# A change to a kernel

A Trainium2 kernel in raw Bass. Each change is traced through the code before it is run; then its result is given, and at the end why.

## The inputs

From the reference program:

~~~python
kernel_name = 'mk_audio_tower_d1_tok_audfeat256_r4_f00f58'
~~~

The reference program's inputs, by name, type and shape:

~~~text
x: float32 [8, 4, 750]
L0_tok_W1: float32 [64, 4]
L0_tok_b1: float32 [64]
L0_tok_W2: float32 [64, 64]
L0_tok_b2: float32 [64]
L0_tok_W3: float32 [64, 4]
L0_tok_b3: float32 [64]
L0_tok_W4: float32 [64, 64]
L0_tok_b4: float32 [64]
L0_attn_wqv_w: float32 [1536, 64]
L0_attn_wqv_b: float32 [1536]
L0_attn_wk: float32 [8, 64]
L0_attn_fanin_w: float32 [64, 64]
L0_attn_fanin_b: float32 [64]
L0_ffn_Wg: float32 [8, 64]
L0_ffn_bg: float32 [8]
L0_ffn_W1: float32 [8, 256, 64]
L0_ffn_b1: float32 [8, 256]
L0_ffn_W2: float32 [8, 64, 256]
L0_ffn_b2: float32 [8, 64]
~~~

## The kernel

This version passes the check below. Parts that the changes do not touch are left out, as marked.

~~~python
import concourse.bass as bass
from concourse import mybir
from contextlib import ExitStack
F32 = mybir.dt.float32
BF16 = mybir.dt.bfloat16
ALU = mybir.AluOpType
ACT = mybir.ActivationFunctionType
AX = mybir.AxisListType
B, DIMS, L, D = 8, 4, 750, 64
TOK = B * L
ROUNDS = 8
HALF = L // 2
CH = 125
NC = TOK // CH
NH = 8
HP = NH // 2
# ... lines 17 to 41 stand in the diff
NVC = TC // VCH
PRODUCTS = ((0, 0), (0, 1), (1, 0), (1, 1), (0, 2), (2, 0))
LOW = -3.0e38
# ... lines 45 to 65 stand in the diff
    def flat_ext(self, k, lo, hi):
        return self.ext[k][lo:hi, :, :, :, :].rearrange("p k h t r -> p (k h t r)")
# ... lines 68 to 93 stand in the diff
            cols = slice(head * D, head * D + D)
            for h in range(2):
                row = b * HALF + h * TC
                queue.dma_start(self.vf[g][32 * j:32 * j + 32, h * HBLK:(h + 1) * HBLK - 1, :],
                                scratch_v[bass.ds(row, 32 * (HBLK - 1)), cols]
                                .rearrange("(t p) d -> p t d", p=32)).then_inc(into, 16)
                queue.dma_start(self.vf[g][32 * j:32 * j + LBLK, (h + 1) * HBLK - 1, :],
# ... lines 101 to 107 stand in the diff
    with whole:
        def sbuf(ctx, name, shape, dt=F32):
            return ctx.enter_context(nc.sbuf_tensor(name, shape, dt))
        def psum(ctx, name, shape):
# ... lines 112 to 127 stand in the diff
        w4d = sbuf(ctx, "w4d", [128, D])
        w3b = sbuf(ctx, "w3b", [7, D])
        select32 = sbuf(ctx, "select32", [128, 128])
        ht = sbuf(ctx, "ht", [128, TC])
        avg = sbuf(ctx, "avg", [128, 128])
        ident = sbuf(ctx, "ident", [128, 128])
        w32 = sbuf(ctx, "w32", [128, 3 * NH * D])
        bq = sbuf(ctx, "bq", [128, HP])
# ... lines 136 to 147 stand in the diff
            x10 = sbuf(inner, "x10", [128, B // 2, HALF])
            x7 = at.flat_ext(0, 0, 7)[:, 0:TOK]
# ... lines 150 to 154 left out
            cleared = semaphore(inner, "cleared")
# ... lines 156 to 164 left out
            with nc.Block() as block:
# ... lines 166 to 184 left out
                def _(pool):
                    pool.memset(state[:, :, 0:1], 0.0).then_inc(zeroed, 1)
# ... lines 187 to 193 stand in the diff
                    pe.wait_ge(zeroed, 3)
                    def into(b, h, lo=0, hi=128):
# ... lines 196 to 262 left out
                def _(vec):
                    links = [0]
                    def link(ins):
                        links[0] += 1
                        ins.then_inc(chain, 1)
                        vec.wait_ge(chain, links[0])
# ... lines 269 to 290 left out
                    vec.tensor_tensor(wkr[:, :], wkc[:, :], wks[:, :], ALU.mult)
                    link(vec.tensor_scalar(wka[:, :], wka[:, :], TINY, None, ALU.max))
# ... lines 293 to 302 stand in the diff
                    vec.tensor_tensor(bqw[:, :], bq[:, :], wkr[:, :], ALU.mult).then_inc(signs_made, 1)
# ... lines 304 to 307 left out
        with ExitStack() as inner:
            cen = sbuf(inner, "cen", [128, TC])
            sq = sbuf(inner, "sq", [128, TC])
            std = sbuf(inner, "std", [CH, NCC, 2])
# ... lines 312 to 324 stand in the diff
            px = psum(inner, "px", [128, 512])
            py = psum(inner, "py", [128, 512])
# ... lines 327 to 330 left out
            std_made = semaphore(inner, "std_made")
# ... lines 332 to 336 left out
            signed_kept = semaphore(inner, "signed_kept")
            zero_set = semaphore(inner, "zero_set")
            ks_sum = semaphore(inner, "ks_sum")
            ks_kept = semaphore(inner, "ks_kept")
            part = semaphore(inner, "part")
# ... lines 342 to 349 left out
            def cols(c):
                return slice(c * EC, (c + 1) * EC)
# ... lines 352 to 357 left out
            def bank(c):
                return (px, py)[c % 2]
            NSTEP = 3 * (NQC - 1)
            rows_v = scratch_v.rearrange("(h c p) d -> c p h d", h=2, p=VCH)
            rows_ks = scratch_ks.rearrange("(h k) (b a t) -> k a h b t", k=3, b=B, a=2)
            with nc.Block() as block:
                @block.sync
                def _(sp):
                    for c in range(NVC):
                        if not on_act(c):
                            sp.wait_ge(v_made, 2 * c + 2)
# ... lines 369 to 381 stand in the diff
                def _(pe):
# ... lines 383 to 392 left out
                    def spread(c):
                        pe.wait_ge(rstd_made, c + 1)
                        for k in range(SUB):
                            for h in range(2):
                                mm = pe.matmul(px[64 * h:64 * h + 64, k * CH:(k + 1) * CH],
                                               rstd[:, SUB * c + k, h:h + 1].to_broadcast([CH, D]),
                                               ident[0:CH, 0:CH], start=True, stop=True)
                        mm.then_inc(spread_made, 1)
                    def sums(c):
                        if c == 0:
                            pe.wait_ge(x_made, NQC)
# ... lines 404 to 410 stand in the diff
                            (mean, var, spread)[u % 3](1 + u // 3)
# ... lines 412 to 422 left out
                    def v(k):
                        pe.wait_ge(x_made, -(-(k + 1) * VCH // EC))
                        for f in range(2):
                            if k:
                                pe.wait_ge(v_made, 2 * k - 1 + f)
                            for h in range(2):
                                mm = pe.matmul(pv[f][0:VCH, h, :], xt[64 * h:64 * h + 64, k * VCH:(k + 1) * VCH],
                                               w32[64 * h:64 * h + 64, (1 + f) * 512:(2 + f) * 512], start=True, stop=True)
                            mm.then_inc(v_sum, 1)
                    pe.wait_ge(eps_set, 3)
# ... lines 433 to 442 stand in the diff
                    spread(0)
                    pe.wait_ge(signed_kept, 2)
# ... lines 445 to 451 left out
                def _(pool):
                    pool.memset(eps[:, :], EPS).then_inc(eps_set, 1)
# ... lines 454 to 469 stand in the diff
                    pool.wait_ge(part, 1)
                    pool.tensor_tensor(ks32, ks32, kparts[0], ALU.subtract).then_inc(part, 1)
                    pool.wait_ge(part, 2)
                    pool.tensor_copy(kparts[1], ks32).then_inc(part, 1)
                    pool.wait_ge(part, 3)
                    pool.tensor_tensor(ks32, ks32, kparts[1], ALU.subtract).then_inc(part, 1)
# ... lines 476 to 482 stand in the diff
                        act.wait_ge(cen_made, c + 1)
                        act.activation(sq[:, cols(c)], cen[:, cols(c)], ACT.Square).then_inc(sq_made, 1)
                    def root(c):
                        act.wait_ge(var_sum, c + 1)
                        act.activation(std[:, SUB * c:SUB * c + SUB, :], py[0:CH, 0:2 * SUB].rearrange("p (k a) -> p k a", a=2),
# ... lines 488 to 494 stand in the diff
                        if u < NSTEP and u % 3 == 1:
# ... lines 496 to 510 left out
                    def first_pair(part):
# ... lines 512 to 519 left out
                        at.load_part(part, act, 0, 0, 0, scratch_x, scratch_qk, scratch_ks, scratch_v)
# ... lines 521 to 529 stand in the diff
                        for n in queries_of(k):
# ... lines 531 to 538 left out
                def _(vec):
# ... lines 540 to 562 left out
                    for k in range(NVC):
# ... lines 564 to 582 stand in the diff
        sums_made = semaphore(ctx, "sums_made")
        bank_set = semaphore(ctx, "bank_set")
        ex_made = semaphore(ctx, "ex_made")
        z_made = semaphore(ctx, "z_made")
        rz_made = semaphore(ctx, "rz_made")
        a_made = semaphore(ctx, "a_made")
        ext_made = semaphore(ctx, "ext_made")
# ... lines 590 to 601 stand in the diff
            return buf.rearrange("p j c -> p (j c)")
        with nc.Block() as block:
            @block.sync
            def _(sp):
                sp.sem_inc(group_done, NG)
                sp.sem_inc(ex_made, 1)
                sp.sem_inc(a_made, 1)
                sp.sem_inc(o_kept, 1)
                for k in range(NQS):
# ... lines 611 to 616 stand in the diff
                    for part in range(NPARTS):
# ... lines 618 to 625 left out
            def _(pe):
                def back(T, g, t, b):
                    pe.wait_ge(a_made, T + 3)
                    if t == 0:
# ... lines 630 to 649 stand in the diff
                def sums(g, b):
                    pe.wait_ge(pair_in[g], b * (16 * NLOADS) + 16 * NLOADS)
# ... lines 652 to 658 stand in the diff
                    bank = sc[t % 2]
                    pe.wait_ge(bank_set, T + 1)
# ... lines 661 to 692 stand in the diff
# ... lines 693 to 701 left out
            def _(act):
                def finish(par, done):
                    act.wait_ge(ring_free, done)
                    act.activation(ex[par][:, :].rearrange("p (h c) -> p h c", h=2)[:, :, 0:HALF], sc[par][:, :, 0:HALF],
                                   ACT.Exp, scale=-2.0 / D ** 0.5,
                                   accum_out=zsum[:, par:par + 1]).then_inc(ex_made, 1)
# ... lines 708 to 735 stand in the diff
                def invert(T, par):
                    vec.wait_ge(z_made, T + 2)
                    vec.reciprocal(rz[:, par:par + 1], rz[:, par:par + 1]).then_inc(rz_made, 1)
                def scale(T, par):
                    vec.wait_ge(rz_made, T + 2)
                    vec.tensor_scalar(ex[par][:, :], ex[par][:, :], rz[:, par:par + 1], None,
                                      ALU.mult).then_inc(a_made, 1)
                def turn(T, n, g, t):
                    vec.wait_ge(a_made, T + 3)
# ... lines 745 to 750 stand in the diff
                                  ex[t % 2][:, :]).then_inc(ext_made, 1)
                def keep(n, g, slot):
                    vec.wait_ge(group_done, n * NG + 4)
# ... lines 754 to 758 left out
                def pair(b, g):
                    n = b * 2 + g
                    vec.wait_ge(pair_in[g], b * (16 * NLOADS) + 16 * NLOADS)
                    vec.wait_ge(halves_made, n + 1)
# ... lines 763 to 776 stand in the diff
                                invert(T, par)
                            if due(A_AT, i, t):
                                scale(T, par)
                            if due(EXT_AT, i, t):
                                if t:
                                    turn(T, n, g, t - 1)
                                else:
# ... lines 784 to 790 stand in the diff
                T = NPAIR * NT - 1
                add_one(T, 1)
                invert(T, 1)
# ... lines 794 to 802 stand in the diff
# ... lines 803 to 810 left out
        fbc = sbuf(ctx, "fbc", [128, 1])
# ... lines 812 to 817 left out
        cen = sbuf(ctx, "cen_d", [128, EC])
        sq = sbuf(ctx, "sq_d", [128, EC])
# ... lines 820 to 826 left out
        part = [sbuf(ctx, f"part{k}", [128, EC]) for k in range(2)]
        acc = [sbuf(ctx, f"sum{k}", [128, EC]) for k in range(2)]
# ... lines 829 to 832 left out
        px = psum(ctx, "px_d", [128, 512])
        py = psum(ctx, "py_d", [128, 512])
# ... lines 835 to 843 left out
        h_made = semaphore(ctx, "h_made")
# ... lines 845 to 848 left out
        std_made = semaphore(ctx, "std_made_d")
# ... lines 850 to 865 left out
        relu_made = semaphore(ctx, "relu_made")
# ... lines 867 to 877 left out
        def cols(c):
            return slice(c * EC, (c + 1) * EC)
        with nc.Block() as block:
            @block.sync
            def _(sp):
# ... lines 883 to 888 stand in the diff
                sp.dma_start(first_of[:, :], A["first"].partition_broadcast(CH)).then_inc(w_gate, 16)
                sp.dma_start(w1t[:, :], A["w1t"]).then_inc(w_up, 16)
                sp.dma_start(b1c[:, :], A["b1c"]).then_inc(w_up, 16)
                sp.dma_start(pick32[:, :, :].rearrange("p e m -> p (e m)"), A["pick"]).then_inc(w_down, 16)
# ... lines 893 to 1085 left out
            @block.vector
# ... lines 1087 to 1093 stand in the diff
                    vec.wait_ge(chain, links[0])
                def gated(c):
                    vec.wait_ge(sg_made, c + 1)
# ... lines 1097 to 1103 stand in the diff
                    vec.tensor_tensor(cen[:, :], h2[:, cols(c)], px[:, 0:EC], ALU.subtract).then_inc(cen_made, 1)
# ... lines 1105 to 1110 left out
                def rows(buf):
                    return buf[:, :, :, :].rearrange("p c a e -> p (c a) e")
# ... lines 1113 to 1142 left out
                def add(n):
# ... lines 1144 to 1155 left out
                    else:
                        vec.wait_ge(y_added, n)
                        x = vec.tensor_tensor(acc[c % 2][:, :], acc[c % 2][:, :], part[n % 2][:, :], ALU.add)
# ... lines 1159 to 1164 stand in the diff
                    gated(c)
# ... lines 1166 to 1190 left out
def arrange(inputs):
# ... lines 1192 to 1202 left out
    both = np.concatenate([xf, xr, ones[0:2]])
    x10, w1b = np.zeros((128, B // 2, HALF), f), np.zeros((128, 2, 128), f)
    for k in range(4):
        w1b[32 * k:32 * k + 10, 0] = straight
        w1b[32 * k:32 * k + 10, 1] = np.roll(straight, D, axis=1)
        for p in range(B // 2):
            x10[32 * k:32 * k + 10, p] = both[:, p * 2 * L + k * HALF:p * 2 * L + (k + 1) * HALF]
# ... lines 1210 to 1217 stand in the diff
        half = slice(D * h, D * h + D)
# ... lines 1219 to 1226 left out
    return {
        "x10": x10.reshape(128, B // 2 * HALF), "x7": np.concatenate([xf, ones]),
        "w1b": w1b.reshape(128, 256), "w2d": np.concatenate([w2, w2]),
        "w4d": np.concatenate([w4, w4]), "w3b": np.concatenate([w3, b3, b4, b4]),
# ... lines 1231 to 1237 stand in the diff
        "w1t": np.concatenate([W1.transpose(2, 0, 1).reshape(D, NE * HID)] * 2),
# ... lines 1239 to 1256 left out
~~~

## The check

Each version is built for the chip and then run in the instruction-level simulator with its race detector on. The run must end, and the outputs must be finite and agree with the reference within bounds. A version can fail by a data race, a semaphore race, a deadlock, NaN or inf, wrong values, a read of memory that it has not written, or a refusal by the build. The simulator fills memory that was never written with NaN and refuses most reads of bytes that still belong to an earlier tile.

## Change 1, to the kernel above

~~~diff
--- before.py
+++ after.py
@@ -17,25 +17,28 @@
 NE, HID = 8, 256
 EPS = 1e-5
 HALF_NH = NH // 2
-ROWS = 16
-NT = -(-HALF // ROWS)
-LROWS = HALF - ROWS * (NT - 1)
+QUADS = 8
+QUARTER = HALF - HALF // 2
+NT = -(-QUARTER // QUADS)
+LQUADS = QUARTER - QUADS * (NT - 1)
+PART = D // 2
+COLS = 2 * QUARTER
 GROUP = 8
 NG = NT // GROUP
 HBLK = -(-HALF // 32)
 HPAD = 32 * HBLK
 NBLK = 2 * HBLK
 LBLK = HALF - 32 * (HBLK - 1)
-RING = 6
+RING = 5
 ACT_NUM, ACT_DEN = 7, 16
-WIN = 2 * ROWS + ROWS - 1
+WIN = 32 + QUADS - 1
 TINY = 2.0 ** -60
 TC = B * HALF
 EC = 500
 NQC = TC // EC
 NCC = TC // CH
 SUB = EC // CH
-NLOADS = 2 + 4 + 4 * HALF_NH + 4 * HALF_NH
+NLOADS = 1 + 4 + 16 + 8 * HALF_NH + 4 * HALF_NH
 NPARTS = 1 + 2 * HALF_NH
 NQS, NVS = HALF_NH, 3
 VCH = 120
@@ -45,21 +48,37 @@
 def reversed_half(buf, b):
     a = buf[64:128, b, L - 1:L]
     return bass.AP(a.tensor, a.offset, [list(a.ap[0]), [-HALF, 2], [-1, HALF]])
-def on_scalar(k):
+def on_scalar(i, part):
+    k = 2 * i + part
     return (k + 1) * ACT_NUM // ACT_DEN > k * ACT_NUM // ACT_DEN
-def made_before(k, scalar):
-    return sum(on_scalar(j) == scalar for j in range(k))
+def quads(t):
+    return LQUADS if t == NT - 1 else QUADS
+def merged(t):
+    return True
+def steps(t):
+    one = [(0, 2)] if merged(t) else [(0, 0), (0, 1)]
+    return one + [(i, part) for i in range(1, quads(t)) for part in range(2)]
+def scalar_step(i, part):
+    return part < 2 and on_scalar(i, part)
+def first_step(t):
+    return sum(len(steps(u)) for u in range(t))
+def made_before(t, k, scalar):
+    return sum(scalar_step(*step) == scalar for u in range(t) for step in steps(u)) \
+        + sum(scalar_step(*step) == scalar for step in steps(t)[:k])
+STEPS = first_step(NT)
+TURN = -(-STEPS // RING) * RING
 class Attention:
     def __init__(self, ctx, sbuf, semaphore):
-        self.qx = [sbuf(ctx, f"qx{k}", [128, HALF_NH, L]) for k in range(2)]
-        self.xs = [sbuf(ctx, f"xs{k}", [128, 2, HALF]) for k in range(2)]
-        self.ksum = [sbuf(ctx, f"ksum{k}", [128, L], BF16) for k in range(2)]
+        self.qx = [sbuf(ctx, f"qx{k}", [128, 2, HALF_NH, L]) for k in range(2)]
+        self.xs = [sbuf(ctx, f"xs{k}", [128, 2, 2, QUARTER]) for k in range(2)]
+        self.ksum = sbuf(ctx, "ksum", [128, L], BF16)
         self.vb = [sbuf(ctx, f"vb{k}", [128, NT, D]) for k in range(2)]
         self.vf = [sbuf(ctx, f"vf{k}", [128, NBLK, D]) for k in range(2)]
         self.ex = [sbuf(ctx, f"ex{k}", [128, 32 * NBLK]) for k in range(2)]
-        self.ext = [sbuf(ctx, f"ext{k}", [128, NBLK, 2, GROUP, ROWS]) for k in range(2)]
+        self.ext = [sbuf(ctx, f"ext{k}", [128, NBLK, 4, GROUP, QUADS]) for k in range(2)]
         self.pair_in = [semaphore(ctx, f"pair_in{k}") for k in range(2)]
         self.xs_stored = semaphore(ctx, "xs_stored")
+        self.h_stored = semaphore(ctx, "h_stored")
         self.ks_stored = semaphore(ctx, "ks_stored")
         self.q_stored = [semaphore(ctx, f"q_stored{k}") for k in range(NQS)]
         self.v_stored = [semaphore(ctx, f"v_stored{k}") for k in range(NVS)]
@@ -68,26 +87,34 @@
     def load_part(self, part, queue, n, b, g, scratch_x, scratch_qk, scratch_ks, scratch_v):
         into = self.pair_in[g]
         if part == 0:
-            queue.dma_start(self.ksum[g][0:3 * HALF_NH, :], scratch_ks[3 * HALF_NH * g:3 * HALF_NH * (g + 1),
-                                                                       bass.ds(b * L, L)]).then_inc(into, 16)
-            queue.dma_start(self.xs[g][:, 0, :], scratch_x[:, bass.ds(b, 1), :].rearrange("p o c -> p (o c)")).then_inc(into, 16)
-            for dup in range(2):
-                for k in range(2):
-                    queue.dma_start(self.qx[g][64 * dup:64 * dup + 64, k:HALF_NH:2, :],
-                                    scratch_qk[bass.ds(n * 2, 2), 64 * k:64 * k + 64, :]
-                                    .rearrange("o p c -> p o c")).then_inc(into, 16)
+            queue.dma_start(self.ksum[0:6 * HALF_NH, :], scratch_ks[6 * HALF_NH * g:6 * HALF_NH * (g + 1),
+                                                                    bass.ds(b * L, L)]).then_inc(into, 16)
+            for h in range(2):
+                for a in range(2):
+                    p0 = 32 * (2 * h + a)
+                    queue.dma_start(self.xs[g][p0:p0 + 32, 0, :, 0:QUARTER - a],
+                                    scratch_x[64 * h:64 * h + 64, bass.ds(b, 1), QUARTER * a:QUARTER * a + QUARTER - a]
+                                    .rearrange("(k w) o c -> w k (o c)", k=2)).then_inc(into, 16)
+            for part_w in range(2):
+                for dup in range(4):
+                    for k in range(2):
+                        row = 64 * k + PART * part_w
+                        queue.dma_start(self.qx[g][32 * dup:32 * dup + 32, part_w, k:HALF_NH:2, :],
+                                        scratch_qk[bass.ds(n * 2, 2), row:row + PART, :]
+                                        .rearrange("o p c -> p o c")).then_inc(into, 16)
         elif part <= HALF_NH:
             j = part - 1
             head = HALF_NH * g + j
             cols = slice(NH * D + head * D, NH * D + head * D + D)
             for h in range(2):
-                row = b * HALF + h * TC
-                p0 = 32 * j + ROWS * h
-                queue.dma_start(self.vb[g][p0:p0 + ROWS, 0:NT - 1, :],
-                                scratch_v[bass.ds(row, ROWS * (NT - 1)), cols]
-                                .rearrange("(t p) d -> p t d", p=ROWS)).then_inc(into, 16)
-                queue.dma_start(self.vb[g][p0:p0 + LROWS, NT - 1, :],
-                                scratch_v[bass.ds(row + ROWS * (NT - 1), LROWS), cols]).then_inc(into, 16)
+                for a in range(2):
+                    row = b * HALF + h * TC + QUARTER * a
+                    p0 = 32 * j + QUADS * (2 * h + a)
+                    queue.dma_start(self.vb[g][p0:p0 + QUADS, 0:NT - 1, :],
+                                    scratch_v[bass.ds(row, QUADS * (NT - 1)), cols]
+                                    .rearrange("(t p) d -> p t d", p=QUADS)).then_inc(into, 16)
+                    queue.dma_start(self.vb[g][p0:p0 + LQUADS - a, NT - 1, :],
+                                    scratch_v[bass.ds(row + QUADS * (NT - 1), LQUADS - a), cols]).then_inc(into, 16)
         else:
             j = part - 1 - HALF_NH
             head = HALF_NH * g + j
@@ -101,7 +128,8 @@
                                 scratch_v[bass.ds(row + 32 * (HBLK - 1), LBLK), cols]).then_inc(into, 16)
 def build(nc, A, out):
     scratch_qk = nc.dram_tensor("scratch_qk", (B * HP, 128, L), F32, kind="Internal").ap()
-    scratch_ks = nc.dram_tensor("scratch_ks", (NH * 3, TOK), BF16, kind="Internal").ap()
+    scratch_h = nc.dram_tensor("scratch_h", (128, TC), F32, kind="Internal").ap()
+    scratch_ks = nc.dram_tensor("scratch_ks", (2 * NH * 3, TOK), BF16, kind="Internal").ap()
     scratch_x = nc.dram_tensor("scratch_x", (128, B, HALF), F32, kind="Internal").ap()
     scratch_v = nc.dram_tensor("scratch_v", (TOK, 2 * NH * D), F32, kind="Internal").ap()
     whole = ExitStack()
@@ -112,16 +140,16 @@
             return ctx.enter_context(nc.psum_tensor(name, shape, F32))
         def semaphore(ctx, name):
             return ctx.enter_context(nc.semaphore(name))
-        hx = sbuf(whole, "hx", [128, B, HALF])
         oacc = sbuf(whole, "oacc", [128, 1 + B, HALF])
-        window = sbuf(whole, "window", [128, NH, WIN])
+        window = sbuf(whole, "window", [128, 2, NH, WIN])
+        ratio = sbuf(whole, "ratio", [128, NH])
         select = sbuf(whole, "select", [128, 128], BF16)
         with ExitStack() as middle:
             at = Attention(middle, sbuf, semaphore)
-            phase_tokens(nc, A, sbuf, psum, semaphore, at, hx, oacc, window, select, scratch_x, scratch_qk, scratch_ks, scratch_v)
-            phase_attend(nc, sbuf, psum, semaphore, at, oacc, window, select, scratch_x, scratch_qk, scratch_ks, scratch_v)
-        phase_feed(nc, A, out, sbuf, psum, semaphore, hx, oacc)
-def phase_tokens(nc, A, sbuf, psum, semaphore, at, hx, oacc, window, select, scratch_x, scratch_qk, scratch_ks, scratch_v):
+            phase_tokens(nc, A, sbuf, psum, semaphore, at, oacc, window, ratio, select, scratch_h, scratch_x, scratch_qk, scratch_ks, scratch_v)
+            phase_attend(nc, sbuf, psum, semaphore, at, oacc, window, ratio, select, scratch_x, scratch_qk, scratch_ks, scratch_v)
+        phase_feed(nc, A, out, sbuf, psum, semaphore, scratch_h, oacc)
+def phase_tokens(nc, A, sbuf, psum, semaphore, at, oacc, window, ratio, select, scratch_h, scratch_x, scratch_qk, scratch_ks, scratch_v):
     with ExitStack() as ctx:
         w1b = sbuf(ctx, "w1b", [128, 2, 128])
         w2d = sbuf(ctx, "w2d", [128, D])
@@ -136,12 +164,12 @@
         bqw = sbuf(ctx, "bqw", [128, HP])
         bv = sbuf(ctx, "bv", [128, 2 * NH * D])
         wkc = sbuf(ctx, "wkc", [128, HP])
-        wkd = sbuf(ctx, "wkd", [128, NH])
-        wka = sbuf(ctx, "wka", [128, NH])
+        wkd = sbuf(ctx, "wkd", [128, 2 * NH])
+        wka = sbuf(ctx, "wka", [128, 2 * NH])
         wks = sbuf(ctx, "wks", [128, HP])
         wkr = sbuf(ctx, "wkr", [128, HP])
         wqr = sbuf(ctx, "wqr", [128, HP, 2, D])
-        signs = sbuf(ctx, "signs", [128, HP, 2, NH])
+        signs = sbuf(ctx, "signs", [128, HP, 2, 2 * NH])
         weights = semaphore(ctx, "weights")
         signs_made = semaphore(ctx, "signs_made")
         with ExitStack() as inner:
@@ -187,7 +215,7 @@
                     pool.memset(last[:, :, 1:2], 0.0).then_inc(zeroed, 1)
                     pool.memset(last[:, :, L:L + 1], 0.0).then_inc(zeroed, 1)
                     pool.memset(signs[:, :, :, :], 0.0).then_inc(cleared, 1)
-                    pool.memset(window[:, :, :], 0.0).then_inc(cleared, 1)
+                    pool.memset(window[:, :, :, :], 0.0).then_inc(cleared, 1)
                 @block.tensor
                 def _(pe):
                     pe.wait_ge(loaded, 16 * NLOAD)
@@ -293,10 +321,15 @@
                     for a in range(2):
                         diag = signs[:, :, a, :]
                         for p in range(HP):
-                            vec.tensor_copy(diag[0:64, p, 2 * p:2 * p + 1], wks[0:64, p:p + 1])
-                            vec.tensor_copy(diag[64:128, p, 2 * p + 1:2 * p + 2], wks[64:128, p:p + 1])
-                    vec.tensor_copy(window[0:64, :, ROWS - 1], wka[0:64, :])
-                    vec.tensor_copy(window[64:128, :, 2 * ROWS - 1], wka[64:128, :])
+                            for k in range(4):
+                                head, lo = 2 * p + k // 2, PART * k
+                                at_k = 2 * HALF_NH * (head // HALF_NH) + HALF_NH * (k % 2) + head % HALF_NH
+                                vec.tensor_copy(diag[lo:lo + PART, p, at_k:at_k + 1], wks[lo:lo + PART, p:p + 1])
+                    for k in range(4):
+                        vec.tensor_copy(window[32 * k:32 * k + 32, :, :, QUADS - 1 + QUADS * k],
+                                        wka[32 * k:32 * k + 32, :].rearrange("p (a n) -> p a n", a=2))
+                    link(vec.reciprocal(ratio[:, :], wka[:, NH:2 * NH]))
+                    vec.tensor_tensor(ratio[:, :], ratio[:, :], wka[:, 0:NH], ALU.mult)
                     link(vec.tensor_scalar(wkr[:, :], wkr[:, :], TINY, None, ALU.max))
                     link(vec.reciprocal(wkr[:, :], wkr[:, :]))
                     link(vec.tensor_tensor(wkr[:, :], wkr[:, :], wks[:, :], ALU.mult))
@@ -312,13 +345,15 @@
             rstd = sbuf(inner, "rstd", [CH, NCC, 2])
             eps = sbuf(inner, "eps", [128, 1])
             hsum = sbuf(inner, "hsum", [128, 2])
-            xt = sbuf(inner, "xt", [128, TC])
-            wqs = sbuf(inner, "wqs", [128, 2, NH])
-            bqs = sbuf(inner, "bqs", [2 * NH, 1])
-            ks32 = cen[0:2 * NH, :]
-            kparts = [sq[0:2 * NH, k * TC // 2:(k + 1) * TC // 2].bitcast(BF16) for k in range(2)]
-            kparts.append(cen[64:64 + 2 * NH, 0:TC // 2].bitcast(BF16))
-            qs = [at.qx[1][:, k, :] for k in range(NQS)]
+            xt = oacc[:, 1:, :].rearrange("p b l -> p (b l)")
+            hx = at.flat_ext(1, 0, 128)[:, 0:TC]
+            h_made = semaphore(inner, "h_made")
+            wqs = sbuf(inner, "wqs", [128, 2, 2 * NH])
+            bqs = sbuf(inner, "bqs", [4 * NH, 1])
+            ks32 = cen[0:4 * NH, :]
+            kparts = [sq[0:4 * NH, k * TC // 2:(k + 1) * TC // 2].bitcast(BF16) for k in range(2)]
+            kparts.append(cen[64:64 + 4 * NH, 0:TC // 2].bitcast(BF16))
+            qs = [at.qx[1][:, 0, k, :] for k in range(NQS)]
             vs = [at.flat_ext(0, 0, VCH)[:, k * 2048:(k + 1) * 2048].rearrange("p (h c) -> p h c", h=2) for k in range(NVS)]
             pq = psum(inner, "pq", [128, 2, 512])
             pv = [psum(inner, f"pv{k}", [128, 2, 512]) for k in range(2)]
@@ -369,13 +404,15 @@
                             sp.dma_start(rows_v[c], vs[c % NVS]).then_inc(v_stored[c % NVS], 16)
                         if c == 11:
                             sp.wait_ge(x_made, NQC)
-                            sp.dma_start(scratch_x, xt[:, :].rearrange("p (b l) -> p b l", b=B)).then_inc(xs_stored, 16)
+                            sp.dma_start(scratch_x, xt.rearrange("p (b l) -> p b l", b=B)).then_inc(xs_stored, 16)
                         if c in (14, 15, 16):
                             k = c - 14
                             sp.wait_ge(part, (1, 3, 5)[k])
                             for a in range(2):
-                                sp.dma_start(rows_ks[k, a], kparts[k][NH * a:NH * a + NH, :]
+                                sp.dma_start(rows_ks[k, a], kparts[k][2 * NH * a:2 * NH * a + 2 * NH, :]
                                              .rearrange("h (b t) -> h b t", b=B)).then_inc(ks_stored, 16)
+                    sp.wait_ge(h_made, 1)
+                    sp.dma_start(scratch_h, hx).then_inc(at.h_stored, 16)
                     sp.wait_ge(xs_stored, 16)
                     sp.wait_ge(ks_stored, 96)
                 @block.tensor
@@ -404,7 +441,7 @@
                             pe.wait_ge(std_made, NQC)
                         if c >= 2:
                             pe.wait_ge(ks_kept, c - 1)
-                        pe.matmul(bank(c)[0:2 * NH, 0:EC], wqs[:, :, :].rearrange("p a h -> p (a h)"), xt[:, cols(c)],
+                        pe.matmul(bank(c)[0:4 * NH, 0:EC], wqs[:, :, :].rearrange("p a h -> p (a h)"), xt[:, cols(c)],
                                   start=True, stop=True).then_inc(ks_sum, 1)
                     def step(u):
                         if u < NSTEP:
@@ -433,10 +470,10 @@
                     mean(0)
                     pe.wait_ge(signs_made, 1)
                     for p in range(HP):
-                        pe.matmul(pq[:, 0, 0:NH], wqr[:, p, :, :].rearrange("p a d -> p (a d)"), signs[:, p, 0, :],
+                        pe.matmul(pq[:, 0, 0:2 * NH], wqr[:, p, :, :].rearrange("p a d -> p (a d)"), signs[:, p, 0, :],
                                   start=(p == 0), stop=(p == HP - 1))
                     for p in range(HP):
-                        mm = pe.matmul(pq[0:2 * NH, 1, 0:1], signs[:, p, :, :].rearrange("p a h -> p (a h)"), bq[:, p:p + 1],
+                        mm = pe.matmul(pq[0:4 * NH, 1, 0:1], signs[:, p, :, :].rearrange("p a h -> p (a h)"), bq[:, p:p + 1],
                                        start=(p == 0), stop=(p == HP - 1))
                     mm.then_inc(signed, 1)
                     var(0)
@@ -454,16 +491,17 @@
                     pool.tensor_copy(hsum[:, 0:1], avg[:, 0:1]).then_inc(eps_set, 1)
                     pool.tensor_copy(hsum[:, 1:2], avg[:, 127:128]).then_inc(eps_set, 1)
                     pool.memset(wqs[:, :, :], 0.0).then_inc(zero_set, 1)
-                    pool.memset(at.ksum[0][:, :], 0.0)
+                    pool.memset(at.ksum[:, :], 0.0)
+                    pool.memset(at.xs[0][:, :, :, :], 0.0)
                     pool.memset(at.vb[0][:, NT - 1, :], 0.0)
                     pool.memset(at.vf[0][:, HBLK - 1, :], 0.0)
                     pool.memset(at.vf[0][:, NBLK - 1, :], 0.0).then_inc(prepared, 1)
-                    pool.memset(at.ksum[1][:, :], 0.0)
+                    pool.memset(at.xs[1][:, :, :, :], 0.0)
                     pool.memset(at.vb[1][:, :, :], 0.0)
                     pool.memset(at.vf[1][:, :, :], 0.0)
                     pool.memset(at.ex[0][:, :], 0.0)
                     pool.memset(at.ex[1][:, :], 0.0)
-                    pool.memset(at.ext[1][:, :, :, :, :], 0.0)
+                    pool.memset(at.flat_ext(1, 0, 128)[:, TC:], 0.0)
                     pool.memset(oacc[:, 0, :], 0.0)
                     pool.wait_ge(ks_kept, NQC)
                     pool.tensor_copy(kparts[0], ks32).then_inc(part, 1)
@@ -476,7 +514,7 @@
                     pool.wait_ge(part, 4)
                     pool.tensor_copy(kparts[2], ks32).then_inc(part, 1)
                     pool.wait_ge(part, 5)
-                    pool.tensor_tensor(hx[:, :, :].rearrange("p b l -> p (b l)"), ht[:, :], xt[:, :], ALU.add)
+                    pool.tensor_tensor(hx, ht[:, :], xt, ALU.add).then_inc(h_made, 1)
                 @block.scalar
                 def _(act):
                     def square(c):
@@ -488,7 +526,7 @@
                                        ACT.Sqrt, bias=eps[0:CH, :]).then_inc(std_made, 1)
                     def sums(c):
                         act.wait_ge(ks_sum, c + 1)
-                        act.activation(ks32[:, cols(c)], bank(c)[0:2 * NH, 0:EC], ACT.Identity, bias=bqs[:, :]).then_inc(ks_kept, 1)
+                        act.activation(ks32[:, cols(c)], bank(c)[0:4 * NH, 0:EC], ACT.Identity, bias=bqs[:, :]).then_inc(ks_kept, 1)
                     def step(u):
                         if u < NSTEP and u % 3 == 0:
                             square(1 + u // 3)
@@ -521,9 +559,9 @@
                     square(0)
                     act.wait_ge(signed, 1)
                     act.wait_ge(zero_set, 1)
-                    act.copy(bqs[:, :], pq[0:2 * NH, 1, 0:1])
-                    act.copy(wqs[0:64, 0, :], pq[0:64, 0, 0:NH]).then_inc(signed_kept, 1)
-                    act.copy(wqs[64:128, 1, :], pq[64:128, 0, 0:NH]).then_inc(signed_kept, 1)
+                    act.copy(bqs[:, :], pq[0:4 * NH, 1, 0:1])
+                    act.copy(wqs[0:64, 0, :], pq[0:64, 0, 0:2 * NH]).then_inc(signed_kept, 1)
+                    act.copy(wqs[64:128, 1, :], pq[64:128, 0, 0:2 * NH]).then_inc(signed_kept, 1)
                     act.wait_ge(eps_set, 3)
                     root(0)
                     for k in range(NVC):
@@ -564,19 +602,22 @@
                         step(2 * k)
                         v(k)
                         step(2 * k + 1)
-def phase_attend(nc, sbuf, psum, semaphore, at, oacc, window, select, scratch_x, scratch_qk, scratch_ks, scratch_v):
+def phase_attend(nc, sbuf, psum, semaphore, at, oacc, window, ratio, select, scratch_x, scratch_qk, scratch_ks, scratch_v):
     with ExitStack() as ctx:
         ring = sbuf(ctx, "ring", [128, RING, HALF_NH, L])
         qx, xs, ksum, vb, vf, ex, ext = at.qx, at.xs, at.ksum, at.vb, at.vf, at.ex, at.ext
         pair_in = at.pair_in
         zsum = sbuf(ctx, "zsum", [128, 2])
         rz = sbuf(ctx, "rz", [128, 2])
+        kx = sbuf(ctx, "kx", [128, 2, NT])
         zero = oacc[0:8, 0, :]
         sc = [psum(ctx, f"sc{k}", [128, 2, 512]) for k in range(2)]
         acc = [psum(ctx, f"acc{k}", [128, 512]) for k in range(2)]
         kept = psum(ctx, "kept", [128, 2, 512])
         turn_c = semaphore(ctx, "turn_c")
         halves_made = semaphore(ctx, "halves_made")
+        low_made = semaphore(ctx, "low_made")
+        kx_made = semaphore(ctx, "kx_made")
         made_vec = semaphore(ctx, "made_vec")
         made_act = semaphore(ctx, "made_act")
         ring_free = semaphore(ctx, "ring_free")
@@ -590,12 +631,16 @@
         group_done = semaphore(ctx, "group_done")
         o_kept = semaphore(ctx, "o_kept")
         NPAIR = 2 * B
-        NA = made_before(HALF, True)
-        NV = HALF - NA
+        NA = made_before(NT - 1, STEPS, True)
+        NV = STEPS - NA
+        NM = sum(merged(t) for t in range(NT))
+        KX = 400
         EXP_AT, FILL_AT, Z_AT, RZ_AT, A_AT, EXT_AT, KEEP_AT = 6, 8, 9, 10, 12, 14, 15
         BACK_AT, FORWARD_AT = 2, 5
         def rows(t):
-            return LROWS if t == NT - 1 else ROWS
+            return len(steps(t))
+        def merges_before(t):
+            return sum(merged(u) for u in range(t))
         def due(place, i, t):
             return i == min(place, rows(t) - 1)
         def flat(buf):
@@ -611,6 +656,7 @@
                     sp.wait_ge(at.q_stored[k], 16 * len(range(k, B * HP, NQS)))
                 for k in range(NVS):
                     sp.wait_ge(at.v_stored[k], 16 * len(range(k, NVC, NVS)))
+                sp.wait_ge(at.h_stored, 16)
                 def load(n, b, g):
                     sp.wait_ge(group_done, n * NG + 1)
                     sp.sem_inc(turn_c, 1)
@@ -630,20 +676,21 @@
                         pe.wait_ge(o_kept, b * 2 + (g + 1))
                     for u in range(4):
                         h, w0 = u // 2, 32 * (u % 2)
-                        pe.matmul(acc[g][32 * u:32 * u + 32, 0:HALF], vb[g][:, t, w0:w0 + 32],
-                                  ex[t % 2][:, h * HPAD:h * HPAD + HALF],
+                        pe.matmul(acc[g][32 * u:32 * u + 32, 0:COLS], vb[g][:, t, w0:w0 + 32],
+                                  ex[t % 2][:, h * HPAD:h * HPAD + COLS],
                                   start=(t == 0), stop=False, skip_group_check=True)
                 def forward(T, g, q, part, parts):
                     if part == 0:
                         pe.wait_ge(ext_made, T + 2)
-                    cols = min(GROUP * ROWS, HALF - q * GROUP * ROWS)
+                    lo = q * GROUP * QUADS
+                    cols = min(GROUP * QUADS, QUARTER - lo)
                     buf = ext[(NG * g + q) % 2]
                     for k in range(part * NBLK // parts, (part + 1) * NBLK // parts):
                         for u in range(4):
                             h, w0 = u // 2, 32 * (u % 2)
-                            mm = pe.matmul(acc[g][32 * u:32 * u + 32, GROUP * ROWS * q:GROUP * ROWS * q + cols],
+                            mm = pe.matmul(acc[g][32 * u:32 * u + 32, 0:COLS].rearrange("p (a c) -> p a c", a=2)[:, :, lo:lo + cols],
                                            vf[g][:, k, w0:w0 + 32],
-                                           buf[:, k, h, :, :].rearrange("p t r -> p (t r)")[:, 0:cols],
+                                           buf[:, k, 2 * h:2 * h + 2, :, :].rearrange("p a t r -> p a (t r)")[:, :, 0:cols],
                                            start=False, stop=(q == NG - 1 and k == NBLK - 1), skip_group_check=True)
                     if part == parts - 1:
                         mm.then_inc(group_done, 1)
@@ -652,7 +699,13 @@
                     for h in range(2):
                         for j in range(HALF_NH):
                             mm = pe.matmul(kept[32 * j:32 * j + 32, h, 0:HALF], select[:, 32 * j:32 * j + 32],
-                                           ksum[g][:, h * HALF:(h + 1) * HALF], start=True, stop=True)
+                                           ksum[:, h * HALF:(h + 1) * HALF], start=True, stop=True)
+                    for j in range(HALF_NH):
+                        for part in range(2):
+                            mm = pe.matmul(kept[32 * j:32 * j + 32, 0, KX:KX + NT],
+                                           window[:, part, HALF_NH * g + j, QUADS - 1:QUADS + 31],
+                                           xs[g][:, 0, part, 0:QUARTER:QUADS], start=(part == 0), stop=(part == 1),
+                                           skip_group_check=True)
                     mm.then_inc(sums_made, 1)
                 def tile(n, g, t, b):
                     T = n * NT + t
@@ -661,32 +714,31 @@
                     if t == NT - 1:
                         pe.wait_ge(bank_set, (n + 1) * NT)
                         sums(1 - g, b + g)
-                    for i in range(rows(t)):
-                        k = ROWS * t + i
-                        if on_scalar(k):
-                            pe.wait_ge(made_act, n * NA + made_before(k + 1, True))
+                    for i, (quad, part) in enumerate(steps(t)):
+                        if scalar_step(quad, part):
+                            pe.wait_ge(made_act, n * NA + made_before(t, i + 1, True))
                         else:
-                            pe.wait_ge(made_vec, n * NV + made_before(k + 1, False))
-                        slot = (HALF * g + k) % RING
+                            pe.wait_ge(made_vec, n * NV + made_before(t, i + 1, False))
+                        slot = (first_step(t) + i) % RING
                         for h in range(2):
                             for j in range(HALF_NH):
                                 mm = pe.matmul(bank[32 * j:32 * j + 32, h, 0:HALF],
-                                               window[:, HALF_NH * g + j, ROWS - 1 - i:3 * ROWS - 1 - i],
+                                               window[:, min(part, 1), HALF_NH * g + j, QUADS - 1 - quad:QUADS + 31 - quad],
                                                ring[:, slot, j, h * HALF:(h + 1) * HALF],
                                                start=False, stop=(i == rows(t) - 1), skip_group_check=True)
-                        mm.then_inc(ring_free, 1)
+                        mm.then_inc(ring_free, 1 if t < NT - 1 or i < rows(t) - 1 else 1 + TURN - STEPS)
                         if i == BACK_AT:
                             if t >= 2:
                                 back(T - 2, g, t - 2, b)
                             else:
                                 back(T - 2, 1 - g, NT - 2 + t, b)
                         if i == FORWARD_AT and t % GROUP:
-                            part = t % GROUP - 1
                             if t >= GROUP:
-                                forward(n * NT + (t // GROUP * GROUP - 1), g, t // GROUP - 1, part, GROUP - 1)
+                                forward(n * NT + (t // GROUP * GROUP - 1), g, t // GROUP - 1, t % GROUP - 1, GROUP - 1)
                             else:
-                                forward(n * NT - 1, 1 - g, NG - 1, part, GROUP - 1)
+                                forward(n * NT - 1, 1 - g, NG - 1, t % GROUP - 1, GROUP - 1)
                 pe.matmul(acc[1][:, 0:HALF], zero[:, 0:128], zero[:, 0:HALF], start=True, stop=False, skip_group_check=True)
+                pe.matmul(acc[1][:, HALF:COLS], zero[:, 0:128], zero[:, 0:COLS - HALF], start=True, stop=False, skip_group_check=True)
                 for h in range(2):
                     mm = pe.matmul(sc[1][:, h, 0:HALF], zero[:, 0:128], zero[:, 0:HALF], start=True, stop=True)
                 mm.then_inc(ring_free, RING)
@@ -708,28 +760,46 @@
                 def pair(b, g):
                     n = b * 2 + g
                     act.wait_ge(pair_in[g], b * (16 * NLOADS) + 16 * NLOADS)
-                    act.mul(xs[g][:, 1, :], xs[g][:, 0, :], -0.5).then_inc(halves_made, 1)
+                    act.mul(xs[g][:, 1, :, :], xs[g][:, 0, :, :], -0.5).then_inc(halves_made, 1)
                     act.wait_ge(halves_made, n + 1)
                     for t in range(NT):
-                        for i in range(rows(t)):
-                            k = ROWS * t + i
-                            if on_scalar(k):
-                                act.wait_ge(ring_free, n * HALF + (k + 1))
-                                act.activation(flat(ring[:, (HALF * g + k) % RING, :, :]), flat(qx[g][:, :, :]), ACT.Abs,
-                                               bias=xs[g][:, 1, k:k + 1], scale=0.5).then_inc(made_act, 1)
+                        for i, (quad, part) in enumerate(steps(t)):
+                            k = first_step(t) + i
+                            c = QUADS * t + quad
+                            if scalar_step(quad, part):
+                                act.wait_ge(ring_free, n * TURN + (k + 1))
+                                act.activation(flat(ring[:, k % RING, :, :]), flat(qx[g][:, part, :, :]), ACT.Abs,
+                                               bias=xs[g][:, 1, part, c:c + 1], scale=0.5).then_inc(made_act, 1)
                             if due(EXP_AT, i, t):
-                                finish((t + 1) % 2, n * HALF + (ROWS * t + RING))
+                                finish((t + 1) % 2, n * TURN + (first_step(t) + RING))
                 with act.Fori(0, B) as b:
                     pair(b, 0)
                     pair(b, 1)
-                act.wait_ge(ring_free, NPAIR * HALF + RING)
-                finish((NT - 1) % 2, NPAIR * HALF + RING)
+                act.wait_ge(ring_free, NPAIR * TURN + RING)
+                finish((NT - 1) % 2, NPAIR * TURN + RING)
             @block.vector
             def _(vec):
-                def fill(n, par, pair, tiles):
-                    vec.wait_ge(sums_made, n + pair)
-                    vec.wait_ge(ex_made, n * NT + tiles)
-                    vec.tensor_copy(sc[par][:, :, 0:HALF], kept[:, :, 0:HALF]).then_inc(bank_set, 1)
+                def key_sums(pairs, g):
+                    vec.wait_ge(sums_made, pairs)
+                    vec.tensor_scalar(kx[:, g, :], kept[:, 0, KX:KX + NT], -0.5, None, ALU.mult).then_inc(kx_made, 1)
+                def fill(pairs, g, t, done):
+                    par = t % 2
+                    vec.wait_ge(kx_made, pairs)
+                    vec.wait_ge(ex_made, done)
+                    if merged(t):
+                        vec.tensor_scalar(sc[par][:, :, 0:HALF], kept[:, :, 0:HALF], kx[:, g, t:t + 1], None,
+                                          ALU.add).then_inc(bank_set, 1)
+                    else:
+                        vec.tensor_copy(sc[par][:, :, 0:HALF], kept[:, :, 0:HALF]).then_inc(bank_set, 1)
+                def both(n, g, t):
+                    slot = first_step(t) % RING
+                    c = QUADS * t
+                    for j in range(HALF_NH):
+                        vec.tensor_scalar(ring[:, slot, j, :], qx[g][:, 0, j, :], xs[g][:, 0, 0, c:c + 1],
+                                          ratio[:, HALF_NH * g + j:HALF_NH * g + j + 1], ALU.max, ALU.mult).then_inc(low_made, 1)
+                    vec.wait_ge(low_made, n * (HALF_NH * NM) + HALF_NH * (merges_before(t) + 1))
+                    vec.scalar_tensor_tensor(flat(ring[:, slot, :, :]), flat(qx[g][:, 1, :, :]), xs[g][:, 0, 1, c:c + 1],
+                                             flat(ring[:, slot, :, :]), ALU.max, ALU.add).then_inc(made_vec, 1)
                 def add_one(T, par):
                     vec.wait_ge(ex_made, T + 3)
                     vec.tensor_scalar(rz[:, par:par + 1], zsum[:, par:par + 1], 1.0, None, ALU.add).then_inc(z_made, 1)
@@ -745,6 +815,7 @@
                     if t == 0 and g == 0:
                         for k in range(NVS):
                             vec.wait_ge(at.v_stored[k], 16 * len(range(k, NVC, NVS)))
+                        vec.wait_ge(at.h_stored, 16)
                     if t % GROUP == 0:
                         vec.wait_ge(group_done, n * NG + (t // GROUP + 3))
                     vec.transpose(ext[(NG * g + t // GROUP) % 2][:, :, :, t % GROUP, :],
@@ -763,14 +834,23 @@
                     for t in range(NT):
                         T = n * NT + (t - 1)
                         par = (t + 1) % 2
-                        for i in range(rows(t)):
-                            k = ROWS * t + i
-                            if not on_scalar(k):
-                                vec.wait_ge(ring_free, n * HALF + (k + 1))
-                                vec.tensor_scalar(flat(ring[:, (HALF * g + k) % RING, :, :]), flat(qx[g][:, :, :]),
-                                                  xs[g][:, 0, k:k + 1], xs[g][:, 1, k:k + 1], ALU.max, ALU.add).then_inc(made_vec, 1)
+                        for i, (quad, part) in enumerate(steps(t)):
+                            k = first_step(t) + i
+                            c = QUADS * t + quad
+                            if not scalar_step(quad, part):
+                                vec.wait_ge(ring_free, n * TURN + (k + 1))
+                            if part == 2:
+                                both(n, g, t)
+                            elif not scalar_step(quad, part):
+                                vec.tensor_scalar(flat(ring[:, k % RING, :, :]), flat(qx[g][:, part, :, :]),
+                                                  xs[g][:, 0, part, c:c + 1], xs[g][:, 1, part, c:c + 1],
+                                                  ALU.max, ALU.add).then_inc(made_vec, 1)
                             if due(FILL_AT, i, t):
-                                fill(n, (t + 1) % 2, 2 if t == NT - 1 else 1, t + 2)
+                                if t == NT - 1:
+                                    key_sums(n + 2, 1 - g)
+                                    fill(n + 2, 1 - g, 0, n * NT + (t + 2))
+                                else:
+                                    fill(n + 1, g, t + 1, n * NT + (t + 2))
                             if due(Z_AT, i, t):
                                 add_one(T, par)
                             if due(RZ_AT, i, t):
@@ -784,7 +864,8 @@
                                     turn(T, n, 1 - g, NT - 1)
                             if t == GROUP and due(KEEP_AT, i, t):
                                 keep(n, 1 - g, b + g)
-                fill(0, 0, 1, 1)
+                key_sums(1, 0)
+                fill(1, 0, 0, 1)
                 with vec.Fori(0, B) as b:
                     pair(b, 0)
                     pair(b, 1)
@@ -794,9 +875,11 @@
                 scale(T, 1)
                 turn(T, NPAIR, 1, NT - 1)
                 keep(NPAIR, 1, B)
-def phase_feed(nc, A, out, sbuf, psum, semaphore, hx, oacc):
+def phase_feed(nc, A, out, sbuf, psum, semaphore, scratch_h, oacc):
     with ExitStack() as ctx:
         h2 = sbuf(ctx, "h2", [128, TC])
+        hx = sbuf(ctx, "hx", [128, TC])
+        h_in = semaphore(ctx, "h_in")
         xt = sbuf(ctx, "xt_d", [128, TC])
         sg = sbuf(ctx, "sg", [128, TC])
         cp = sbuf(ctx, "cp", [128, TC], BF16)
@@ -883,6 +966,7 @@
                 sp.dma_start(fant[:, :], A["fant"]).then_inc(w_first, 16)
                 sp.dma_start(avg[:, :], A["avg"]).then_inc(w_first, 16)
                 sp.dma_start(fbc[:, :], A["fbc"]).then_inc(w_first, 16)
+                sp.dma_start(hx[:, :], scratch_h).then_inc(h_in, 16)
                 sp.dma_start(ident[:, :], A["ident"]).then_inc(w_gate, 16)
                 sp.dma_start(wgt[:, :], A["wgt"]).then_inc(w_gate, 16)
                 sp.dma_start(bg[:, :], A["bg"].partition_broadcast(CH)).then_inc(w_gate, 16)
@@ -1087,7 +1171,6 @@
             def _(vec):
                 links = [0]
                 flat = oacc[:, 1:, :].rearrange("p b l -> p (b l)")
-                hflat = hx[:, :, :].rearrange("p b l -> p (b l)")
                 def link(ins):
                     links[0] += 1
                     ins.then_inc(chain, 1)
@@ -1097,7 +1180,7 @@
                     vec.tensor_tensor(sg[:, cols(c)], flat[:, cols(c)], sg[:, cols(c)], ALU.mult).then_inc(g_made, 1)
                 def added(c):
                     vec.wait_ge(y_sum, c + 1)
-                    vec.scalar_tensor_tensor(h2[:, cols(c)], px[:, 0:EC], fbc[:, 0:1], hflat[:, cols(c)],
+                    vec.scalar_tensor_tensor(h2[:, cols(c)], px[:, 0:EC], fbc[:, 0:1], hx[:, cols(c)],
                                              ALU.add, ALU.add).then_inc(h_made, 1)
                 def center(c):
                     vec.wait_ge(mean_sum, c + 1)
@@ -1159,6 +1242,7 @@
                     x.then_inc(y_added, 1)
                 gated(0)
                 vec.wait_ge(w_first, 48)
+                vec.wait_ge(h_in, 16)
                 added(0)
                 center(0)
                 for c in range(1, NQC):
@@ -1210,8 +1294,10 @@
     w, bias, wk = g["L0_attn_wqv_w"], g["L0_attn_wqv_b"], g["L0_attn_wk"]
     select = np.zeros((128, 128), f)
     for p in range(128):
-        if not on_scalar(p % ROWS):
-            select[3 * (p // 32):3 * (p // 32) + 3, p] = -0.5
+        for part in range(2):
+            if not on_scalar(p % QUADS, part):
+                lo = 3 * (HALF_NH * part + p // 32)
+                select[lo:lo + 3, p] = -0.5
     avg, fant, pick = np.zeros((128, 128), f), np.zeros((128, 128), f), np.zeros((128, NE, 128), f)
     wgt = np.zeros((128, 2 * NE), f)
     for h in range(2):
@@ -1231,7 +1317,7 @@
         "ident": np.eye(128, dtype=f), "select": select, "avg": avg,
         "wqr": np.stack([wq, wq], 2).reshape(128, HP * 2 * D),
         "wqv": np.concatenate([w.T, w.T]), "bq": bias[0:NH * D].reshape(HP, 128).T, "bv": bias[NH * D:],
-        "wkc": wk.reshape(HP, 128).T, "wkd": np.concatenate([wk.T, wk.T]),
+        "wkc": wk.reshape(HP, 128).T, "wkd": np.tile(wk.reshape(NH, 2, PART).transpose(2, 1, 0).reshape(PART, 2 * NH), (4, 1)),
         "fant": fant, "fbc": np.concatenate([g["L0_attn_fanin_b"]] * 2)[:, None],
         "wgt": wgt, "bg": g["L0_ffn_bg"],
         "first": np.arange(NE, 0, -1).astype(f), "pick": pick.reshape(128, NE * 128),
~~~

### Trace

1. Hunks in order.
- Constants: `ROWS` gives way to `QUADS=8`, `QUARTER=188`, `NT=24`, `LQUADS=4`, `COLS=376`, `RING=5`, `NLOADS`.
- Helpers: `steps`, `first_step`, `made_before`, `TURN`.
- `Attention`: `qx` doubles, `xs` is reshaped, `ksum` becomes single, `ext` is reshaped, `h_stored` is new.
- `load_part`: new splits for `ksum`, `xs`, `qx`, `vb`.
- `build`: `scratch_h` is new, `scratch_ks` doubles, `window` gains a dimension of 2, `ratio` is new.
- Tokens phase: `signs`, `wka`, `wqs`, `bqs` widen; `xt` aliases `oacc`; `hx` aliases `ext[1]`; the H store is new; the memsets change.
- Attend phase: `kx`, `low_made`, `kx_made`, a merged step, new ring counts, new `acc` columns, `h_stored` waits.
- Feed phase: `hx` is reloaded from `scratch_h`.
- `arrange`: `select` and `wkd`.

2. Load count. Part 0 issues 1+4+16=21, the `vb` parts 4·8=32, the `vf` parts 4·4=16. The total is 69, and `NLOADS = 1 + 4 + 16 + 32 + 16` is 69.

3. Ring counts. A full tile has 1+14=15 steps and the last has 1+6=7, so `STEPS`=23·15+7=352 and `TURN`=355. Step k of pair n waits for `n*TURN + k+1`. With 5 initial credits, step 10 of pair 0 waits for 11, which is 5 plus steps 0..5 consumed; slot 0 was last used by step 5. Across pairs, step 0 of pair 1 waits for 356 = 5+351, so steps 0..350 are consumed, and slot 0 was last used by 350. Step 1 waits for 357, which needs the final increment of 1+3=4 after step 351, the user of slot 1. `finish` waits for `n*TURN + first_step(t)+5`, exactly the end of the previous tile. The counts hold.

4. Merged step. `both` issues four `tensor_scalar` into the slot, waits for `low_made` at 96n+4(t+1) (`NM`=24), then adds the second maximum in place with `made_vec`. Steps (0,0) and (0,1) give 7//16=0 and 14//16=0, so both parts are vector parts and `select` carries -0.5 for both. The missing -0.5·x arrives through `kx`. Window slice 7:39 at quad 0 has its entries at 7+8k, so only rows 8k of each 32 receive `kx`. `ratio` is wka0/wka1 and the slice is part 1, so the value agrees. The reciprocal is linked before the product that reads it.

5. PSUM. Does `kept[..., 0, KX:KX+NT]` with `start=True` damage columns 0:375 of that bank? The Trainium skill's PSUM page says a first matmul clears bits, not data, and those sums are already complete. Columns 400:424 fit the 512-column bank. The second zero matmul on `acc[1][:, 375:376]` clears bits in 0:375 too, but the data there is zero, so overwrite and add agree.

6. Single `ksum`. Loading pair m waits for `group_done` at 3m+1, reached in tile 7 of pair m-1. PE ran the `sums` for pair m-1 before that pair began, so its `ksum` reads are over. `sums(1-g)` then waits on `pair_in`. Closed.

7. Shapes. `scratch_ks` has 48 rows, so h=16, and `kparts[k][16a:16a+16]` matches. The bias matmul gives 32 rows for `bqs`. The transpose target has 24·4·8=768 columns, equal to `ex`. Forward's last group has 188-128=60 columns. `xs` column 187 for a=1 is cleared by the Pool memset. The extra `vb` row is zero.

8. Space in attend, bytes per partition: qx 48000, xs 6016, ksum 1500, vb 12288, vf 12288, ex 6144, ext 49152, ring 60000, oacc 13500, window 2496, ratio 32, select 256, kx 192, zsum and rz 16. The sum is 211880, against about 208 KiB. It fits by about 900 bytes.

9. `xt` in `oacc`. The `scratch_x` store is waited on by `sp.wait_ge(xs_stored, 16)` inside the tokens block, so later `keep` writes are safe once the blocks change.

10. `hx` in `ext[1]`. Pool writes flat elements 0:3000 of `ext[1]` and raises `h_made`; SP then issues `sp.dma_start(scratch_h, hx).then_inc(at.h_stored, 16)`. SP leaves the tokens block after waiting only on `xs_stored` and `ks_stored`. The DMA may therefore still be reading `ext[1]` when attend begins. A wait on two other semaphores says nothing about it: the DMA page gives completion order only through a transfer's own full semaphore count.

11. Who writes `ext[1]` first in attend, and after which wait? In `turn`, `vec.wait_ge(at.h_stored, 16)` sits under `if t == 0 and g == 0`. In pair(0, 0), tile 0, the EXT place takes the else branch: `turn(T, n, 1 - g, NT - 1)`, which is g=1, t=23. The condition is false. Since 23 % 8 = 7, the `group_done` wait is skipped as well. The buffer is `ext[(3*1 + 23 // 8) % 2]` = `ext[5 % 2]` = `ext[1]`. The transpose writes `[:, :, :, 7, :]`, flat offsets 56..63 of every 64, of which 56..63, 120..127 and so on up to 2936..2943 lie inside `hx`.

12. Can another wait cover it? This turn waits for `a_made` T+3 = 2: one from SP's initial `sem_inc`, issued before SP's own `h_stored` wait, and one from `scale(-1, 1)`. That needs `rz_made`, `z_made`, then `ex_made` 2, then ACT's `finish`, which waits for `ring_free` 5, raised by PE after its zero matmuls. The vector steps wait on `pair_in[0]`, filled for pair 0 by ACT's loads in the tokens phase. SP's `h_stored` wait precedes only its loads for later pairs, and PE first waits on `pair_in[1]` in tile 23. No printed line on this path follows `h_stored`. The guarded call, `turn(..., g=0, t=0)`, comes one tile later and targets `ext[0]`.

13. Does leaving the block drain the transfer? The kernel waits separately in attend on `q_stored` and `v_stored` for stores from the tokens block, so block exit is not what orders them. The left-out ACT and SP lines carry no new `h_stored` wait, since the diff would show it.

14. Remaining places. PE's early `forward` on `ext[1]` reads finite `hx` values against a zero `vf[1]`, giving zero. The feed load of `scratch_h` follows SP's `h_stored` wait, and Vector waits on `h_in`. Both close.

15. Weighing. Counts, values, space and shapes hold. The one open pair is the DMA read of `ext[1]` for `scratch_h` against Vector's first transpose into it. In time the store probably finishes well before a whole tile has run, so the values would likely be right, but nothing orders the two accesses. The forecast is that the race detector reports a data race there.

Verdict before the run: it fails with a data race (chance of passing: 14 in 100).

### Result

The version failed with a data race.

~~~text
RaceCondition: Single-core race (core 0)
WRITE(ext1) without proper synchronization with prior op READ(ext1) that updates h_stored to 16, but this WRITE only waited on h_stored >= 0. The prior op is SDMA packets on HWDGE queue of SP (qSPDynamicHW) engines 0,1,2,3,4,5,6,7,8,9,10,11,12,13,14,15 (#43 on engine 0).
Prior Instruction I-825 :  SP DMACopy wait:S[h_made]>=1 out=[dt.float32@scratch_h_set:[[3000, 128], [1, 3000]]] in=[dt.float32@ext1_set:[[6144, 128], [1, 3000]]] queue=qSPDynamicHW mode=Copy oob_is_err=True cce_op=AluOpType.bypass single_packet=False ant_dge_precooked=True  update:S[h_stored]+=16
Current Instruction I-13052 : DVE StreamTranspose wait:S[a_made]>=R[DVE_tmp_13027] out=[dt.float32@ext1_set+56:[[6144, 128], [64, 96], [1, 8]]] in=[dt.float32@ex1_set:[[768, 128], [1, 768]]]  update:S[ext_made]++1
~~~

## Trying a fix

Steps 10 to 12 found this fault: the message's READ is the SP copy I-825 from `ext1`, and I-13052 is the transpose at offset 56, with `h_stored >= 0` known. The wait needs the guard of that first turn, `g == 1` and `t == NT - 1`.

~~~diff
--- before.py
+++ after.py
@@ -816,4 +816,5 @@
                         for k in range(NVS):
                             vec.wait_ge(at.v_stored[k], 16 * len(range(k, NVC, NVS)))
+                    if t == NT - 1 and g == 1:
                         vec.wait_ge(at.h_stored, 16)
                     if t % GROUP == 0:
~~~

The first write into `ext[1]` now follows the full count of 16, and later transposes follow it on Vector. SP issued the copy in the tokens block and nothing in attend feeds it, so the wait cannot close a cycle. No count or space changes. The remaining risk is a second fault in the feed phase or in the values that the race hid; the traced counts and layouts make that the smaller weight. Chance of passing: 80 in 100.

The patched version passed the check.

The run confirms that the moved wait orders the copy of `ext1` before the transpose, and that the race hid no second fault; the patched version was not run on a chip. The patch cures the fault and keeps the whole change. It gives up overlap of the store with that first transpose and the Vector work behind it. An `h_stored` wait by SP at the end of the tokens block should also serve, as the `xs_stored` wait there does for `scratch_x` in step 9 (not run).

## Why change 1 failed

The rule comes from the message and from the DMA page of the Trainium skill: a transfer's own full completion count shows that it is done, and Vector had waited for none of it. A later DMA's write in the same ring also comes after this copy's reads there, but the waits before this transpose include none that follows such a write on the copy's 16 rings. A chip is exposed too, because an overwritten `hx` would reach `scratch_h` and the feed phase. The store probably ends in time (not run).

In the earlier kernel `hx` was its own SBUF tensor and no printed DMA read `ext[1]`, which protected the same transpose.

The trace in hindsight. The forecast was right, and by the real cause. Step 10 put one thing too strictly: a transfer's own full count is not the only order, since within one ring a later packet's write also comes after an earlier packet's read. Its conclusion stands, because the stores behind `xs_stored` and `ks_stored` were issued before this copy. Step 11 decided it by evaluating the guard with that call's arguments, and step 12 by finding no link to `h_stored` in the chain of waits. Recounted and correct: 69 loads, `STEPS` 352, `TURN` 355, 211880 bytes, offset 56.

Step 13 rested partly on left-out lines. The result settles its doubt for the checker: leaving the block does not order the store before the transpose. The patched version differs from the failing one only in the guard, so the ring counts, PSUM use, shapes and space closed in steps 2 to 8 hold under the check.

To carry over. When a change parks data in a reused buffer and stores it by DMA across a phase boundary, find the first later write of that exact buffer, prologue and wrapped-around calls included. Evaluate the guard of the completion wait with that call's arguments.
